# Mixture-of-experts feed-forward layers before and after causal multi-head attention

A Trainium2 kernel in raw Bass, and a series of changes to it. Each change is traced through the code, then its result is given.

The kernel keeps four batches of 1024 rows in `xs` and runs a mixture-of-experts layer, causal attention with a bias per key, and a second mixture-of-experts layer, with one program per engine in a single `Block`. In the expert layers Pool scatters normalised rows to `sorted_x` and gathers results from `sorted_y`, while PE multiplies, ACT applies `Tanh` and DVE combines. Attention takes four heads per unit through the 12 `STEPS`: PE forms `scores` in `ps_s`, ACT writes their exponentials to the double buffer `pT[s % 2]`, and `weigh` multiplies them with `vaug` into `ps_o`. A first pass, one or two units ahead, finds the row maxima that the scores subtract. Counting semaphores such as `s_s`, `s_e`, `s_pv`, `s_red` and `s_free` order the engines.

## The inputs

The reference program's inputs, by name, type and shape:

~~~text
L0_attn_x: float32 [4, 1024, 128]
L0_attn_w_qkv: float32 [128, 384]
L0_attn_w_proj: float32 [128, 128]
L0_ffn_router_w: float32 [128, 14]
L0_ffn_rms_w: float32 [14, 128]
L0_ffn_w1: float32 [14, 128, 256]
L0_ffn_w2: float32 [14, 256, 128]
L0_ffn_rms_w_s: float32 [2, 128]
L0_ffn_w1_s: float32 [2, 128, 256]
L0_ffn_w2_s: float32 [2, 256, 128]
~~~

## The kernel

This version passes the check below. Parts that the changes do not touch are left out, as marked.

~~~python
import math
from contextlib import ExitStack
import concourse.bass as bass
import numpy as np
from concourse import mybir
from concourse.alu_op_type import AluOpType as ALU
F32 = mybir.dt.float32
BF16 = mybir.dt.bfloat16
U32 = mybir.dt.uint32
I32 = mybir.dt.int32
ACT = mybir.ActivationFunctionType
AXX = mybir.AxisListType.X
P = 128
BATCH, SEQ, D = 4, 1024, 128
HEADS, DH = 16, 8
HID = 256
E_ROUTED, E_SHARED = 14, 2
EXPERTS = E_ROUTED + E_SHARED
LN_EPS, RMS_EPS, GATE_EPS = 1e-5, 1.1920929e-07, 1e-9
TILES = BATCH * SEQ // P
BT = SEQ // P
CT = 4
CHUNK = CT * P
CHUNKS = TILES // CT
HALVES = [(e, half) for e in range(E_ROUTED, EXPERTS) for half in range(2)]
NH = len(HALVES)
SHARED = NH * CHUNKS // 2
RING = 4
GROUPS = 2
GT = TILES // GROUPS
GC = CHUNKS // GROUPS
TOP_K = 2
RTILES = (TOP_K * GT * P + E_ROUTED * (P - 1)) // P
PAIRS = (RTILES + 1) // 2
RTILES = 2 * PAIRS
RS = 16
UNROLL = 4
LOOPS = (5, 2)
ROUTED = GROUPS * PAIRS
LATE = SHARED + ROUTED
BLOCK = 4
BLOCKS = GT // BLOCK
MOVES = TOP_K * GT
MOVE_SEMS = 2
SCATTERS, GATHERS = (0, 1, 4, 5), (2, 3, 6, 7)
GH = 4
UNITS = HEADS // GH
PARTS = 3
TERMS = PARTS * PARTS * DH
PASS1_ROWS = TERMS + PARTS
PASS2_ROWS = PASS1_ROWS + PARTS
HALF = 512
VW = DH + 1
MASKED = -1e30
STEPS = [(jt, max(HALF * ih, P * jt), HALF * (ih + 1) - max(HALF * ih, P * jt), ih)
         for ih in range(2) for jt in range(4 * (ih + 1))]
NS = len(STEPS)
LAST_OF_HALF = {0: 3, 1: NS - 1}
def first_pass_banks():
    banks = []
    for it in range(BT):
        if it >= 4:
            banks += [([(h, it, 0, HALF)], 0) for h in range(GH)]
        width = P * (it % 4 + 1)
        each = {1: 4, 2: 2, 3: 1, 4: 1}[it % 4 + 1]
        for h0 in range(0, GH, each):
            banks.append(([(h, it, HALF * (it // 4), width) for h in range(h0, h0 + each)], it // 4))
    return banks
BANKS = first_pass_banks()
NB = len(BANKS)
BANKS_IN = [3, 3, 3, 3, 4, 4, 3, 3, 2, 3, 4, 3]
AHEAD = 8
EARLY = sum(BANKS_IN[AHEAD:])
assert sum(BANKS_IN) == NB
def banks_at(s):
    if s < AHEAD:
        first = EARLY + sum(BANKS_IN[:s])
        return range(first, first + BANKS_IN[s]), 1
    first = sum(BANKS_IN[AHEAD:s])
    return range(first, first + BANKS_IN[s]), 2
TURN = 6
FIRST_STEPS = [(0, 0, s) for s in range(TURN)]
BODY_STEPS = ([(0, 0, s) for s in range(TURN, NS)] + [(0, g, s) for g in range(1, UNITS) for s in range(NS)]
              + [(1, 0, s) for s in range(TURN)])
LAST_STEPS = BODY_STEPS[:-TURN]
# ... lines 86 to 100 left out
NEXT_BATCHS = ("xn0", "xn1", "q0", "q1", "k0", "k1", "v0", "v1")
START = [(0, 0, 0, n) for n in (*NEXT_BATCHS, "max")]
USES = [(db, g, s, n) for db, g, s in BODY_STEPS for n in uses_at(g, s)]
USES_LAST = [(db, g, s, n) for db, g, s in LAST_STEPS for n in uses_at(g, s)
             if n not in NEXT_BATCHS and (g, s, n) != (UNITS - 1, 8, "max")]
END = [(1, 0, 1, "o1"), (1, 0, 2, "att0"), (1, 0, 3, "att1"), (1, 0, 4, "proj0"), (1, 0, 5, "proj1")]
def numbered(uses, g, s, db=0):
    return [(i, n) for i, (d, ug, us, n) in enumerate(uses) if (d, ug, us) == (db, g, s)]
SHARED_FIRST = NH
CHOOSE_AT = [5, 6, 7, 8, 9]
PLACE_AT = [11, 12, 13, 14, 15]
EXPS_AT = 7
RANKS_CHUNK = [4, 4]
RANKS_AT = 9
ADD_AT = [8, 9, 12, 13, 15, 16, 18, 19]
STATS_PAIRS = [17, 18]
NORMED_AT = 20
PROLOGUE_PAIRS = [21, 22]
STEPS_ADD_AT = [0, 0, 1, 1, 2, 3, 4, 5]
PROLOGUE_LATE = len(NEXT_BATCHS) - len(PROLOGUE_PAIRS)
LATE_ADD_AT = [8, 9, 12, 13, 15]
Q_PARTS_FROM, K_PARTS_FROM = 1, 5
POOLS_BATCH = 2
POOLS_CHUNKS = range(POOLS_BATCH * BT // CT, (POOLS_BATCH + 1) * BT // CT)
STATS_AT = [7, 8, 9, 10]
NORM_TILES = BT // len(STATS_AT)
NORMED_IN = [3, 3, 2]
def build(nc, x, x_rows, w_qkv, w_proj, router_w, rms_w, w1, w2, rms_w_s, w1_s, w2_s, alibi, out):
    ctx = ExitStack()
    with ctx:
        def sb(name, shape, dt=F32):
            return ctx.enter_context(nc.sbuf_tensor(name, shape, dt))
        def sem(name):
            return ctx.enter_context(nc.semaphore(name))
        xs = sb("xs", [P, TILES, D])
        w12 = sb("w12", [P, EXPERTS, 2 * HID])
        w1s = w12[:, :, 0:HID]
        w2s = w12[:, :, HID:2 * HID].rearrange("p e (c d) -> p e c d", d=D)
        wr = sb("wr", [P, E_ROUTED])
        rms_rows = sb("rms_rows", [EXPERTS, D])
        rms_cols = sb("rms_cols", [P, EXPERTS])
        wqkv = sb("wqkv", [P, 3 * D])
        wproj = sb("wproj", [P, D])
        ident = sb("ident", [P, P])
        identb = sb("identb", [P, P], BF16)
        maskb = sb("maskb", [P, P], BF16)
        experts_row = sb("experts_row", [P, E_ROUTED])
        minus_half = sb("minus_half", [P, GT])
        ln_eps = sb("ln_eps", [P, GT])
        one = sb("one", [P, 1])
        stats = sb("stats", [P, GT, 6])
        mv = sb("mv", [P, TILES, 2])
        var_eps = sb("var_eps", [P, GT])
        rstd = sb("rstd", [P, GT])
        ms = sb("ms", [P, GT])
        rr = sb("rr", [P, TILES])
        inv_rms = sb("inv_rms", [P, TILES])
        xT2 = [sb(f"xT{i}", [P, CHUNK]) for i in range(2)]
        work = sb("work", [P, 2 * RING, CHUNK])
        th = [work[:, i, :] for i in range(RING)]
# ... lines 161 to 187 left out
        def table(*dims, rows=P):
            at = taken[0]
            taken[0] += int(np.prod(dims))
            assert taken[0] <= 4 * SEQ
            flat = region_a[0:rows, :, :].rearrange("p a n -> p (a n)")[:, at:taken[0]]
            if len(dims) == 2:
                return flat.rearrange("p (a b) -> p a b", b=dims[1])
            return flat.rearrange("p (a b c) -> p a b c", b=dims[1], c=dims[2])
# ... lines 196 to 213 left out
        def xh_tile(t):
            return xh[:, (t + GT) % TILES, :]
# ... lines 216 to 229 left out
        ONES_ROWS = 16 * 2 * (UNITS - 1)
# ... lines 231 to 240 left out
        sorted_x = [nc.dram_tensor(f"sorted_x{i}", [RTILES * P, D], F32, kind="Internal").ap()
                    for i in range(GROUPS)]
        sorted_y = [nc.dram_tensor(f"sorted_y{i}", [RTILES * P, D], F32, kind="Internal").ap()
                    for i in range(GROUPS)]
        q_scr = nc.dram_tensor("q_scr", [5, DH, HEADS, SEQ], BF16, kind="Internal").ap()
        k_scr = nc.dram_tensor("k_scr", [PARTS, DH, HEADS, SEQ], BF16, kind="Internal").ap()
        a_scr = nc.dram_tensor("a_scr", [PARTS, HEADS, SEQ], BF16, kind="Internal").ap()
        m_scr = nc.dram_tensor("m_scr", [2, PARTS, GH, BT, P], BF16, kind="Internal").ap()
        banks = ctx.enter_context(nc.psum_tensor("banks", [P, 8, 512], F32))
# ... lines 250 to 300 left out
        def moved(first, count):
            return [(s_moved[i], 16 * (sum(n % MOVE_SEMS == i for n in range(first + count))))
                    for i in range(MOVE_SEMS) if any(n % MOVE_SEMS == i for n in range(first, first + count))]
# ... lines 304 to 309 left out
        s_alp = sem("a_bias_parts_made")
        s_ones = sem("a_ones_loaded")
        s_alw = sem("a_bias_written")
        s_alr = sem("a_bias_rows")
        s_pw = sem("a_parts_written")
        s_rows = [sem(f"a_rows_loaded{g}") for g in range(UNITS)]
        s_mp = sem("a_max_parts")
        s_mw = sem("a_max_written")
        s_mrow = sem("a_max_rows")
        s_va = sem("a_values_ready")
        s_b1 = sem("a_first_pass_bank")
        s_red = sem("a_first_pass_reduced")
        s_s = sem("a_scores")
        s_e = sem("a_probs")
        s_pv = sem("a_outputs")
        s_ot = sem("a_output_in_sbuf")
        s_max = sem("a_maxima")
        s_oz = sem("a_output_bank_zeroed")
        s_out = sem("result_written")
        block = ctx.enter_context(nc.Block())
        @block.sync
        def _(sp):
            def load_batch(b):
                sp.dma_start(xs[:, b * BT:(b + 1) * BT, :], x[:, b * BT:(b + 1) * BT, :]).then_inc(s_x[b], 16)
            sp.dma_start(al[0:HEADS, :], alibi).then_inc(s_al, 16)
            for b in range(GT // BT):
                load_batch(b)
            for dst, src in ((wr[:, :], router_w),
# ... lines 338 to 341 left out
                sp.dma_start(dst, src).then_inc(s_wsh, 16)
            for b in range(GT // BT, BATCH):
                load_batch(b)
            def fill(i):
                for at in range(0, RTILES, TILES):
                    n = min(TILES, RTILES - at)
                    sp.dma_start(sorted_x[i][at * P:(at + n) * P, :], x_rows[0:n * P, :]).then_inc(s_fill[i], 16)
            fill(0)
            for dst, src in ((w1s[:, 0:E_ROUTED, :], w1.rearrange("e d f -> d e f")),
# ... lines 351 to 356 left out
            def constant_rows():
                sp.wait_ge(s_c, 1)
                for g in range(UNITS - 1):
                    for rows in (qs[g][TERMS:PASS1_ROWS], ks[g][PASS1_ROWS:PASS2_ROWS]):
                        sp.dma_start(rows.rearrange("p h (c n) -> p (h c) n", n=P),
                                     onesb[0:PARTS, :].unsqueeze(1).to_broadcast([PARTS, GH * BT, P])
                                     ).then_inc(s_ones, 16)
            def write_bias():
                sp.wait_ge(s_alp, 1)
                sp.dma_start(a_scr.rearrange("c h n -> h c n"), ap[0:HEADS, :, :]).then_inc(s_alw, 16)
                sp.wait_ge(s_alw, 16)
                for g in range(UNITS - 1):
                    bias_rows(g)
            def bias_rows(g):
                sp.dma_start(ks[g][TERMS:PASS1_ROWS, :, :],
                             a_scr[:, g * GH:(g + 1) * GH, :]).then_inc(s_alr, 16)
# ... lines 373 to 380 left out
            def load_rows(g):
                for a in range(PARTS):
                    rows = slice(a * PARTS * DH, (a + 1) * PARTS * DH)
                    for dst, src in ((qs[g], q_scr[a:a + PARTS]), (ks[g], k_scr)):
                        sp.dma_start(dst[rows, :, :], src[:, :, g * GH:(g + 1) * GH, :].rearrange(
                            "c d h n -> (c d) h n")).then_inc(s_rows[g], 16)
            def max_rows(b, g):
                u = b * UNITS + g
                sp.wait_ge(s_mp, u + 1)
                sp.dma_start(m_scr[g % 2].rearrange("c h t p -> (h t) c p"), mp[:, :, :]).then_inc(s_mw, 16)
                sp.wait_ge(s_mw, 16 * u + 16)
                sp.dma_start(qs[g][PASS1_ROWS:PASS2_ROWS, :, :],
                             m_scr[g % 2].rearrange("c h t p -> c h (t p)")).then_inc(s_mrow, 16)
            def rows_of(b, g, before):
                sp.wait_ge(s_pv, 2 + (before * UNITS + g + 1) * NS)
                load_rows(g)
            def pairs(f):
                o = ffn[f]
                def load(r, i, k):
                    q0 = r * PAIRS + k
                    if k >= 2 or r:
                        sp.wait_ge(o.pt, UNROLL * i + q0 - 1)
                    rows = sorted_x[r].rearrange("(j t p) d -> j p t d", p=P, t=2)
                    sp.dma_start(xld[q0 % 2][:, :, :], rows[bass.ds(UNROLL * i + k, 1)].rearrange(
                        "j p t d -> (j p) t d")).then_inc(o.xl[q0 % 2], 16)
# ... lines 406 to 422 left out
            sp.wait_ge(ffn[0].add, GROUPS * BLOCKS)
            sp.wait_ge(s_ones, ONES_ROWS)
            for rows in (qs[UNITS - 1][TERMS:PASS1_ROWS], ks[UNITS - 1][PASS1_ROWS:PASS2_ROWS]):
                sp.dma_start(rows, ks[0][PASS1_ROWS:PASS2_ROWS, :, :]).then_inc(s_alr, 16)
# ... lines 427 to 446 left out
        def _(pool):
# ... lines 448 to 476 left out
            def powers(t0, n, rms):
                v = slice(t0, t0 + n)
                w = slice(0, n)
                nc.gpsimd.tensor_tensor(var_eps[:, w], mv[:, v, 1], ln_eps[:, w], ALU.add)
                pool.drain()
                nc.gpsimd.tensor_tensor(rstd[:, w], var_eps[:, w], minus_half[:, w], ALU.pow)
                pool.drain()
                if not rms:
                    return
                nc.gpsimd.tensor_tensor(ms[:, w], mv[:, v, 1], rstd[:, w], ALU.mult)
                pool.drain()
                nc.gpsimd.tensor_tensor(ms[:, w], ms[:, w], rstd[:, w], ALU.mult)
                pool.drain()
                nc.gpsimd.tensor_scalar(ms[:, w], ms[:, w], RMS_EPS, None, ALU.add)
                pool.drain()
                nc.gpsimd.tensor_tensor(rr[:, v], ms[:, w], minus_half[:, w], ALU.pow)
                pool.drain()
                nc.gpsimd.tensor_tensor(inv_rms[:, v], ms[:, w], rr[:, v], ALU.mult)
                pool.drain()
                nc.gpsimd.tensor_tensor(rr[:, v], rr[:, v], rstd[:, w], ALU.mult)
                pool.drain()
            def ffn_norms(f):
                o = ffn[f]
                for b in range(BATCH):
                    pool.wait_ge(o.mv, b + 1)
                    powers(b * BT, BT, True)
                    if b != POOLS_BATCH:
                        pool.drain().then_inc(o.rr, 1)
                        continue
                    if f:
                        pool.wait_ge(s_free, 1 + len(START) + (BATCH - 1) * len(USES) + len(USES_LAST) + len(END))
                    for c in range(b * BT // CT, (b + 1) * BT // CT):
                        for t in range(c * CT, (c + 1) * CT):
                            nc.gpsimd.tensor_scalar(xh_tile(t), xs[:, t, :], mv[:, t, 0:1], rr[:, t:t + 1],
                                                    ALU.subtract, ALU.mult)
                        pool.drain().then_inc(o.xh2, 1)
            def scatter(f, r):
                o = ffn[f]
                pool.wait_ge(o.pos, r + 1)
                pool.wait_ge(s_fill[r], 16 * -(-RTILES // TILES))
                for t in range(GT):
                    for k in range(TOP_K):
                        n = MOVES * SCATTERS[GROUPS * f + r] + TOP_K * t + k
                        if n >= MOVE_SEMS:
                            pool.wait_ge(s_moved[n % MOVE_SEMS], 16 * (n // MOVE_SEMS))
                        nc.gpsimd.indirect_dma_start(
                            out=sorted_x[r], out_offset=bass.IndirectOffsetOnAxis(ap=pos[r][:, k, t:t + 1], axis=0),
                            in_=xh_tile(r * GT + t), in_offset=None).then_inc(s_moved[n % MOVE_SEMS], 16)
            def gather(f, r):
                o = ffn[f]
                for i in range(2):
                    pool.wait_ge(o.ys[i], 16 + 16 * sum(q % 2 == i for q in range((r + 1) * PAIRS)))
                for t in range(GT):
                    for k in range(TOP_K):
                        n = MOVES * GATHERS[GROUPS * f + r] + TOP_K * t + k
                        pool.wait_ge(s_moved[n % MOVE_SEMS], 16 * (n // MOVE_SEMS))
                        nc.gpsimd.indirect_dma_start(
                            out=got[r][:, k, t, :], out_offset=None, in_=sorted_y[r],
                            in_offset=bass.IndirectOffsetOnAxis(ap=pos[r][:, k, t:t + 1], axis=0),
                            ).then_inc(s_moved[n % MOVE_SEMS], 16)
            def split(src, parts, tmp, n):
                nc.gpsimd.tensor_tensor(parts[:n, 0, :], src[:n, :], one[:n, :].to_broadcast([n, SEQ]), ALU.mult)
                pool.drain()
                nc.gpsimd.tensor_tensor(tmp[:n, :], src[:n, :], parts[:n, 0, :], ALU.subtract)
                pool.drain()
                nc.gpsimd.tensor_copy(parts[:n, 1, :], tmp[:n, :])
                pool.drain()
                nc.gpsimd.tensor_tensor(parts[:n, 2, :], tmp[:n, :], parts[:n, 1, :], ALU.subtract)
            def values(b):
                v = vst[:, :, :].rearrange("p t (h d) -> p t h d", d=DH)
                for jt in range(BT):
                    if not isinstance(b, int):
                        pool.wait_ge(s_pv, 2 + b * UNITS * NS - (BT - 1 - jt))
                    nc.gpsimd.tensor_tensor(vaug[:, jt, :, 0:DH], v[:, jt, :, :],
                                            one[:, :].unsqueeze(2).to_broadcast([P, HEADS, DH]),
                                            ALU.mult).then_inc(s_va, 1)
            def norm(b):
                pool.wait_ge(s_mv, b + 1)
                powers(0, BT, False)
                pool.drain().then_inc(s_rr, 1)
            def make_parts(b, base, names):
                at = {n: i for i, (_, _, _, n) in enumerate(names)}
                pool.wait_ge(s_free, base + at["q1"] + 2)
                pool.wait_ge(s_pw, 128 * b)
                split(qf, qp, rest, P)
                pool.drain().then_inc(s_parts, 1)
                pool.wait_ge(s_free, base + at["k1"] + 2)
                split(kf, kp, rest, P)
                pool.drain().then_inc(s_parts, 1)
            ffn_norms(0)
            scatter(0, 0)
            scatter(0, 1)
            pool.wait_ge(s_alp, 1)
            nc.gpsimd.memset(vaug[:, :, :, DH:VW], 1.0)
            pool.drain()
            gather(0, 0)
            norm(0)
            pool.wait_ge(s_free, 1 + len(START) - 1)
            values(0)
            gather(0, 1)
            with pool.Fori(0, BATCH - 1) as b:
                norm(b + 1)
                make_parts(b + 1, len(START) + b * len(USES), USES)
                pool.wait_ge(s_free, 2 + len(START) + b * len(USES) + [u[3] for u in USES].index("v1"))
                values(b + 1)
            ffn_norms(1)
            for r in range(GROUPS):
                scatter(1, r)
            for r in range(GROUPS):
                gather(1, r)
        @block.scalar
        def _(act):
            def transposed(f, i):
                o = ffn[f]
                act.wait_ge(o.xt, i + 1)
                if i < CHUNKS:
                    nc.scalar.activation(xT[i], ps_t[i % 2], ACT.Copy).then_inc(o.xts, 1)
                else:
                    act.wait_ge(o.h, LATE + NH * (i - CHUNKS - 1) if i >= CHUNKS + 2 else SHARED)
                    nc.scalar.activation(xT[i % 2], ps_t[0], ACT.Copy).then_inc(o.xts, 1)
            def exps(f, r):
                act.wait_ge(ffn[f].lgs, r + 1)
                nc.scalar.activation(ex[:, :, :], below[:, :, :], ACT.Exp).then_inc(ffn[f].ex, 1)
            def run_ffn(f, prologue=False):
                o = ffn[f]
                def tanh(n):
                    act.wait_ge(o.h, n + 1)
                    nc.scalar.activation(th[n % RING], ps_h[n % RING], ACT.Tanh, scale=0.5).then_inc(o.t, 1)
# ... lines 605 to 607 left out
                for c in range(GC, CHUNKS):
                    act.wait_ge(o.u, RING + c - GC + 1)
                    transposed(f, c)
                for n in range(SHARED_FIRST, SHARED):
# ... lines 612 to 614 left out
                def bring(r, i, k):
                    q0 = r * PAIRS + k
                    act.wait_ge(o.pt, UNROLL * i + q0 + 1)
                    act.wait_ge(o.h, SHARED + UNROLL * i + q0 - 1)
                    nc.scalar.activation(xTp[q0 % 2][:, :], ps_tp[q0 % 2][:, 0:2 * P],
                                         ACT.Copy).then_inc(o.pe, 1)
                def pair_tanh(r, i, k):
                    q0 = r * PAIRS + k
                    act.wait_ge(o.h, SHARED + UNROLL * i + q0 + 1)
                    nc.scalar.activation(th[q0 % 2], ps_h[q0 % 2], ACT.Tanh, scale=0.5).then_inc(o.t, 1)
                def out_rows(r, i, k):
                    q0 = r * PAIRS + k
                    act.wait_ge(o.used, RING + SHARED + UNROLL * i + q0 + 1)
                    act.wait_ge(o.ys[q0 % 2], 16 * (UNROLL // 2 * i + q0 // 2 + 1))
                    nc.scalar.activation(ysb[q0 % 2].rearrange("p t d -> p (t d)"),
                                         ps_y[q0 % 2][:, 0:2 * D], ACT.Copy).then_inc(o.ye, 1)
                def store(r, i, k):
                    q0 = r * PAIRS + k
                    act.wait_ge(o.ye, 2 + UNROLL * i + q0 + 1)
                    rows = sorted_y[r].rearrange("(j t p) d -> j p t d", p=P, t=2)
                    act.dma_start(rows[bass.ds(UNROLL * i + k, 1)].rearrange("j p t d -> (j p) t d"),
                                  ysb[q0 % 2][:, :, :]).then_inc(o.ys[q0 % 2], 16)
# ... lines 637 to 658 left out
                for m in range(SHARED):
# ... lines 660 to 662 left out
                    if prologue and m < PROLOGUE_LATE:
                        i = len(PROLOGUE_PAIRS) + m
                        use(None, 0, i, START[i][3])
            def use(b, base, i, name):
                if name[:-1] not in ("xn", "q", "k", "v", "att"):
                    return
                j = int(name[-1])
                cols = slice(j * 512, (j + 1) * 512)
                act.wait_ge(s_use, base + i + 1)
                if name[:-1] == "q" and b is not None:
                    act.wait_ge(s_parts, 2 * b + 2)
# ... lines 674 to 686 left out
                ins.then_inc(s_free, 1)
            def output(u, ih):
                act.wait_ge(s_pv, 2 + u * NS + LAST_OF_HALF[ih] + 1)
                nc.scalar.activation(oT[ih][:, :], ps_o, ACT.Copy).then_inc(s_ot, 1)
            def steps(b0, span, uses):
                base = len(START) + b0 * len(USES)
                before = []
                for db, g, s in span:
# ... lines 695 to 697 left out
                    for pair in range(2):
                        n = u * 2 * NS + 2 * s + pair
                        act.wait_ge(s_s, n + 1)
                        if pair == 0:
                            act.wait_ge(s_pv, u * NS + s + 1)
                        nc.scalar.activation(pT[s % 2][pair][:, :, 0:w], ps_s[pair][:, :, 0:w],
                                             ACT.Exp).then_inc(s_e, 1)
                        if pair == 1:
                            if s == LAST_OF_HALF[0] + 1:
# ... lines 707 to 729 left out
        def _(dve):
# ... lines 731 to 740 left out
            def scale_weights(experts):
                for e in experts:
                    nc.vector.tensor_scalar(w1s[:, e, :], w1s[:, e, :], rms_cols[:, e:e + 1], None, ALU.mult)
                dve.drain()
            def statistics(t0, n, to):
                for t in range(n):
                    nc.vector.bn_stats(stats[:, to % GT + t, :], xs[:, bass.ds(t0 + t, 1), :])
                dve.drain()
                for t in range(n):
                    nc.vector.bn_aggr(mv[:, to + t, :], stats[:, to % GT + t, :])
            def batch_stats(f, b):
                statistics(b * BT, BT, b * BT)
                dve.drain().then_inc(ffn[f].mv, 1)
            def chunk_normed(f, c):
                b = c * CT // BT
                dve.wait_ge(ffn[f].rr, b + 1 if b < POOLS_BATCH else b)
                for t in range(c * CT, (c + 1) * CT):
                    nc.vector.tensor_scalar(xh_tile(t), xs[:, t, :], mv[:, t, 0:1], rr[:, t:t + 1],
                                            ALU.subtract, ALU.mult)
                dve.drain().then_inc(ffn[f].xh, 1)
# ... lines 761 to 771 left out
            def run_ffn(f, prologue=False):
                o = ffn[f]
                def by_tile(a):
                    return a.rearrange("p e t -> p t e")
                def choose(r, part):
                    inv = inv_rms[:, r * GT:(r + 1) * GT]
                    if part == 0:
                        dve.wait_ge(o.lg, (r + 1) * GC)
                        nc.vector.tensor_tensor(
                            lg[:, :, :],
# ... lines 782 to 813 left out
                def flat(a):
                    return a[:, :, :].rearrange("p e t -> p (e t)")
# ... lines 816 to 872 left out
                def activations(n, slot):
                    dve.wait_ge(o.t, n + 1)
                    nc.vector.scalar_tensor_tensor(uu[slot], th[slot], 1.0, ps_h[slot],
                                                   ALU.add, ALU.mult).then_inc(o.u, 1)
                def add_shared(c, n):
                    dve.drain()
                    dve.wait_ge(o.used, RING + n)
                    rows = xs[:, c * CT:(c + 1) * CT, :]
                    nc.vector.scalar_tensor_tensor(rows, ps_y[0].rearrange("p (t d) -> p t d", t=CT), 0.25,
                                                   rows, ALU.mult, ALU.add).then_inc(o.acc, 1)
                def shared_activations(n):
                    dve.wait_ge(o.used, n + 1)
                    activations(n, n % RING)
# ... lines 886 to 906 left out
                def pair_weights(r, i, k):
# ... lines 908 to 910 left out
                    es = both % EXPERTS, both // EXPERTS
                    dve.wait_ge(o.used, RING + SHARED + UNROLL * i + q0 - UNROLL + 1)
                    for a in range(2):
                        last = nc.vector.tensor_copy(w12c[q0 % UNROLL][:, a:a + 1, :],
                                                     w12[:, bass.ds(es[a], 1), :])
                    last.then_inc(o.w1, 1)
                def pair_activations(r, i, k):
                    q0 = r * PAIRS + k
                    dve.wait_ge(o.used, RING + SHARED + UNROLL * i + q0 - 1)
                    activations(SHARED + UNROLL * i + q0, q0 % 2)
                for r in range(GROUPS):
# ... lines 922 to 974 left out
            def join_maxima(parity):
                m = nmax[parity]
                dve.drain()
                nc.vector.tensor_tensor(m[:, :, 4:8], m[:, :, 4:8], nmax1[:, :, :], ALU.min)
                dve.drain().then_inc(s_max, 1)
            def use(b, base, i, g, name, u_next):
                if name[:-1] not in ("o", "proj") and name != "max":
                    return
                dve.wait_ge(s_use, base + i + 1)
                if name == "max":
                    if u_next is not None:
# ... lines 986 to 995 left out
                elif name[0] == "o":
# ... lines 997 to 1001 left out
                    nc.vector.tensor_tensor(
                        att[:, 4 * ih:4 * ih + 4, gg * GH * DH:(gg + 1) * GH * DH
                            ].rearrange("p t (h d) -> p t h d", d=DH),
                        v[:, :, :, 0:DH], rden[:, :, :].unsqueeze(3).to_broadcast([P, 4, GH, DH]),
                        ALU.mult).then_inc(s_free, 1)
                else:
                    rows = xs[:, bass.ds(b * BT + 4 * int(name[-1]), 4), :]
                    nc.vector.tensor_tensor(rows, ps_m.rearrange("p (t d) -> p t d", t=4), rows,
                                            ALU.add).then_inc(s_free, 1)
            def first_parts(kind, part):
                src, parts = (qf, qp) if kind == "q" else (kf, kp)
                if part == 0:
                    if kind == "q":
                        dve.wait_ge(s_alw, 16)
                    dve.wait_ge(s_free, [u[3] for u in START].index(kind + "1") + 2)
                    nc.vector.tensor_copy(parts[:, 0, :], src[:, :])
                if part == 1:
# ... lines 1019 to 1026 left out
            def steps(b0, span, uses, last=False):
                base = len(START) + b0 * len(USES)
                before = []
                for db, g, s in span:
# ... lines 1031 to 1054 left out
                    if last and g == 2 and s < GC:
                        if s == 0:
                            dve.wait_ge(s_parts, 2 * BATCH)
                            dve.wait_ge(s_va, BT * BATCH)
                        chunk_normed(1, s)
                    if last and g == 3 and s == 0:
# ... lines 1061 to 1082 left out
            scale_weights(range(E_ROUTED, EXPERTS))
            dve.drain().then_inc(s_wready, 1)
            for c in range(GC):
                chunk_normed(0, c)
# ... lines 1087 to 1108 left out
        def _(pe):
# ... lines 1110 to 1112 left out
            nc.tensor.transpose(ps_t[0][:, 0:EXPERTS], rms_rows[:, :], ident[0:EXPERTS, 0:EXPERTS]
                                ).then_inc(s_rmsT, 1)
            pe.wait_ge(s_wready, 1)
            def transposes(f, i):
                o = ffn[f]
                c = i if i < CHUNKS else i - GC
                if c in POOLS_CHUNKS:
                    pe.wait_ge(o.xh2, c - POOLS_CHUNKS.start + 1)
                else:
                    pe.wait_ge(o.xh, c + 1 if c < POOLS_CHUNKS.start else c + 1 - len(POOLS_CHUNKS))
                if i >= 2:
                    pe.wait_ge(o.xts, i - 1 if i < CHUNKS else i)
                for t in range(CT):
                    last = nc.tensor.transpose(ps_t[i % 2 if i < CHUNKS else 0][:, t * P:(t + 1) * P],
                                               xh_tile(c * CT + t), ident[:, :])
                last.then_inc(o.xt, 1)
            def logits(f, c):
                pe.wait_ge(ffn[f].xts, c + 1)
                if c == GC:
                    pe.wait_ge(ffn[f].lgs, 1)
                for t in range(CT):
                    at = (c * CT + t) * RS
                    last = mm(ps_l[:, at:at + E_ROUTED], xT[c][:, t * P:(t + 1) * P],
                              wr[:, :], start=True, stop=True)
                last.then_inc(ffn[f].lg, 1)
            def head(f):
                transposes(f, 0)
                for c in range(GC):
                    if c + 1 < GC:
                        transposes(f, c + 1)
                    logits(f, c)
            def run_ffn(f, prologue=False):
                o = ffn[f]
                def hidden(n, x_from):
                    pe.wait_ge(o.u, n + 1)
                    e, half = HALVES[(n if n < SHARED else n - LATE) % NH]
                    mm(ps_h[n % RING], w1s[:, e, half * P:(half + 1) * P], x_from,
                       start=True, stop=True).then_inc(o.h, 1)
                def product(n):
                    m = n if n < SHARED else n - LATE + SHARED
                    c, (e, half) = m // NH, HALVES[m % NH]
                    if m % NH == 0 and c:
                        pe.wait_ge(o.acc, c)
                    if n == LATE:
                        pe.wait_ge(o.ye, 2 + ROUTED - 1)
                    pe.wait_ge(o.u, RING + n + 1)
                    for t in range(CT):
                        last = mm(ps_y[0][:, t * D:(t + 1) * D],
                                  uu[n % RING][:, t * P:(t + 1) * P], w2s[:, e, half, :],
                                  start=(m % NH == 0 and t == 0), stop=(m % NH == NH - 1),
                                  skip_group_check=True)
                    last.then_inc(o.used, 1)
                def ranks(r):
                    pe.wait_ge(o.cho, r + 1)
                    if r:
                        pe.wait_ge(o.pos, r)
                    c = chosen[:, :, :].rearrange("p e t -> p (e t)")
                    w = E_ROUTED * GT
                    mm(ps_r[:, 0:w], tri[:, :], c, start=True, stop=True)
                    mm(ps_r[:, 256:256 + w], onesb[:, :], c, start=True, stop=True).then_inc(o.cnt, 1)
                pe.wait_ge(s_c, 1)
                if f == 0:
                    pe.wait_ge(s_wready, 1)
                for n in range(2):
                    hidden(n, xT[n // NH])
                for n in range(SHARED_FIRST):
                    if n + 2 < SHARED_FIRST:
                        hidden(n + 2, xT[(n + 2) // NH])
                    product(n)
                for c in range(GC, CHUNKS):
                    if c == RANKS_CHUNK[f]:
                        ranks(0)
                    if c == GC + 1:
                        pe.wait_ge(o.acc, 1)
                    transposes(f, c)
                    if c > GC:
                        logits(f, c - 1)
                logits(f, CHUNKS - 1)
                for n in range(SHARED_FIRST, SHARED_FIRST + 2):
                    hidden(n, xT[n // NH])
                for n in range(SHARED_FIRST, SHARED):
                    if n + 2 < SHARED:
                        hidden(n + 2, xT[(n + 2) // NH])
                    product(n)
                    if n == RANKS_AT:
                        ranks(1)
                def pair_transposes(r, i, k):
                    q0 = r * PAIRS + k
                    pe.wait_ge(o.xl[q0 % 2], 16 * (UNROLL // 2 * i + q0 // 2 + 1))
                    if k >= 2 or r:
                        pe.wait_ge(o.pe, UNROLL * i + q0 - 1)
                    for t in range(2):
                        last = nc.tensor.transpose(ps_tp[q0 % 2][:, t * P:(t + 1) * P], xld[q0 % 2][:, t, :],
                                                   ident[:, :])
                    last.then_inc(o.pt, 1)
                def pair_hidden(r, i, k):
                    q0 = r * PAIRS + k
                    pe.wait_ge(o.pe, UNROLL * i + q0 + 1)
                    pe.wait_ge(o.w1, UNROLL * i + q0 + 1)
                    pe.wait_ge(o.u, RING + SHARED + UNROLL * i + q0 - 1)
                    for half in range(2):
                        for a in range(2):
# ... lines 1215 to 1219 left out
                def pair_products(r, i, k):
                    q0 = r * PAIRS + k
                    pe.wait_ge(o.ye, UNROLL * i + q0 + 1)
                    pe.wait_ge(o.u, RING + SHARED + UNROLL * i + q0 + 1)
                    for a in range(2):
                        for half in range(2):
# ... lines 1226 to 1232 left out
                pe.wait_ge(o.pos, GROUPS)
                pe.wait_ge(o.u, RING + SHARED)
                pe.wait_ge(o.acc, GC)
                for r in range(GROUPS):
                    pair_transposes(r, 0, 0)
# ... lines 1238 to 1258 left out
                for m in range(SHARED):
# ... lines 1260 to 1264 left out
                    if m + 2 < SHARED:
                        if (m + 2) % NH == 0:
                            pe.wait_ge(o.xts, CHUNKS + (m + 2) // NH + 1)
                        hidden(LATE + m + 2, xT[(m + 2) // NH % 2])
                    product(LATE + m)
            def first_pass(u, b, g, n):
# ... lines 1271 to 1275 left out
                pe.wait_ge(s_red, u * NB + n + 1)
                for j, (h, it, j0, w) in enumerate(pieces):
                    dst = ps_1[n % 2][:, j * w:(j + 1) * w]
                    diagonal = j0 + w == (it + 1) * P
                    last = mm(dst, qs[g][0:PASS1_ROWS, h, it * P:(it + 1) * P],
                              ks[g][0:PASS1_ROWS, h, j0:j0 + w], start=True, stop=not diagonal)
                    if diagonal:
                        last = mm(dst[:, w - P:w], identb[:, :], maskb[:, :], start=False, stop=True)
                last.then_inc(s_b1, 1)
            def scores(u, g, s, pair):
                jt, i0, w, ih = STEPS[s]
                pe.wait_ge(s_e, u * 2 * NS + 2 * s + pair + 1)
                for j in range(2):
                    h = 2 * pair + j
                    diagonal = i0 == jt * P
                    last = mm(ps_s[pair][:, j, 0:w], ks[g][:, h, jt * P:(jt + 1) * P],
                              qs[g][:, h, i0:i0 + w], start=True, stop=not diagonal)
                    if diagonal:
                        last = mm(ps_s[pair][:, j, 0:P], maskb[:, :], identb[:, :], start=False, stop=True)
                last.then_inc(s_s, 1)
            def weigh(u, b, g, s):
                jt, i0, w, ih = STEPS[s]
                if jt == 0:
                    pe.wait_ge(s_ot, 2 * u + ih + 1)
                if g == 0 and s <= LAST_OF_HALF[0] or g == 0 and jt > LAST_OF_HALF[0]:
                    pe.wait_ge(s_va, BT * b + jt + 1)
                pe.wait_ge(s_e, 2 + u * 2 * NS + 2 * s + 2)
                for h in range(GH):
                    last = mm(ps_o[32 * h:32 * h + VW, i0 - HALF * ih:HALF],
                              vaug[:, jt, g * GH + h, :], pT[s % 2][h // 2][:, h % 2, 0:w],
                              start=(jt == 0), stop=(s == LAST_OF_HALF[ih]))
                last.then_inc(s_pv, 1)
            def use(b, base, i, name, u, g):
                kind, j = (name, 0) if name == "max" else (name[:-1], int(name[-1]))
                cols = slice(512 * j, 512 * (j + 1))
                if kind == "xn" and j == 0:
                    pe.wait_ge(s_xn, b + 1)
                if kind == "max":
                    pe.wait_ge(s_max, u + 1)
                if kind == "o":
                    pe.wait_ge(s_ot, 1 + 2 * u + j + 1)
                pe.wait_ge(s_free, base + i + 1)
                if kind in ("xn", "att"):
                    src = xn if kind == "xn" else att
# ... lines 1320 to 1322 left out
                elif kind in ("q", "k"):
                    at = 0 if kind == "q" else D
                    last = mm(ps_m, wqkv[:, at:at + D], xnT[:, cols], start=True, stop=True)
                elif kind in ("v", "proj"):
# ... lines 1327 to 1338 left out
            def steps(b0, span, uses, last=False):
                base = len(START) + b0 * len(USES)
                for db, g, s in span:
# ... lines 1342 to 1362 left out
                    for i, name in numbered(uses, g, s, db):
                        if name == "max":
                            use(0, base, i, name, u + 1, g + 1)
                        elif name in ("o0", "o1"):
                            use(0, base, i, name, u if name == "o0" else u - 1, 0)
                        else:
                            use(b + 1, base, i, name, 0, 0)
                    weigh(u, b, g, s)
                    for n in todo[3:]:
                        first_pass(u + ahead, bb, gb, n)
            head(0)
            run_ffn(0, True)
            pe.wait_ge(s_oz, 1)
            pe.wait_ge(s_alr, 16 * (UNITS - 1))
            pe.wait_ge(s_ones, ONES_ROWS)
            pe.wait_ge(ffn[0].acc, CHUNKS)
            pe.wait_ge(ffn[0].u, RING + LATE + SHARED)
            for n in range(NB):
                first_pass(0, 0, 0, n)
            use(0, 0, len(START) - 1, "max", 0, 0)
            for n in range(EARLY):
                first_pass(1, 0, 1, n)
            pe.wait_ge(s_mrow, 16)
            scores(0, 0, 0, 0)
            scores(0, 0, 0, 1)
            steps(0, FIRST_STEPS, [])
            with pe.Fori(0, BATCH - 1) as b:
                steps(b, BODY_STEPS, USES)
            steps(BATCH - 1, LAST_STEPS, USES_LAST, True)
            for i, (_, _, _, name) in enumerate(END):
                use(0, len(START) + (BATCH - 1) * len(USES) + len(USES_LAST), i, name,
                    BATCH * UNITS - 1, 0)
                if i == 0:
                    pe.wait_ge(s_red, 2 + BATCH * UNITS * NB)
                    pe.wait_ge(s_e, 2 + 2 * BATCH * UNITS * NS)
                if i < GC:
                    transposes(1, i)
# ... lines 1400 to 1402 left out
def kernel(L0_attn_x, L0_attn_w_qkv, L0_attn_w_proj, L0_ffn_router_w, L0_ffn_rms_w, L0_ffn_w1,
# ... lines 1404 to 1412 left out
    for name, a in (("x", L0_attn_x), ("w_qkv", L0_attn_w_qkv), ("w_proj", L0_attn_w_proj),
# ... lines 1414 to 1418 left out
        aps.append(nc.dram_tensor(name, a.shape, mybir.dt.from_np(a.dtype), kind="ExternalInput").ap())
    out = nc.dram_tensor("out", (BATCH, SEQ, D), F32, kind="ExternalOutput").ap()
    def by_tile(a):
        return a.rearrange("b (t p) d -> p (b t) d", p=P)
# ... lines 1423 to 1426 left out
~~~

## The check

Each version is built for the chip and then run in the instruction-level simulator with its race detector on. The run must end, and the outputs must be finite and agree with the reference within bounds. A version can fail by a data race (a PSUM bank conflict among them), a semaphore race, a deadlock, NaN or inf, wrong values, a read of memory that it has not written, or a refusal by the build. The simulator fills memory that was never written with NaN and refuses most reads of bytes that still belong to an earlier tile.

## Change 1, to the kernel above

This one passes the check and is taken as given; a later change starts from it.

~~~diff
--- before.py
+++ after.py
@@ -56,6 +56,9 @@
          for ih in range(2) for jt in range(4 * (ih + 1))]
 NS = len(STEPS)
 LAST_OF_HALF = {0: 3, 1: NS - 1}
+DIAGONAL = [s for s, (jt, i0, w, ih) in enumerate(STEPS) if i0 == P * jt]
+CAPPED = ([(1, s) for s in DIAGONAL if s < 4] + [(2, s) for s in DIAGONAL if s >= 4]
+          + [(3, s) for s in DIAGONAL])
 def first_pass_banks():
     banks = []
     for it in range(BT):
@@ -144,6 +147,7 @@
         ident = sb("ident", [P, P])
         identb = sb("identb", [P, P], BF16)
         maskb = sb("maskb", [P, P], BF16)
+        seen_probs = sb("seen_probs", [P, 2 * len(CAPPED)])
         experts_row = sb("experts_row", [P, E_ROUTED])
         minus_half = sb("minus_half", [P, GT])
         ln_eps = sb("ln_eps", [P, GT])
@@ -321,6 +325,7 @@
         s_red = sem("a_first_pass_reduced")
         s_s = sem("a_scores")
         s_e = sem("a_probs")
+        s_cap = sem("a_probs_capped")
         s_pv = sem("a_outputs")
         s_ot = sem("a_output_in_sbuf")
         s_max = sem("a_maxima")
@@ -495,9 +500,9 @@
                 pool.drain()
                 nc.gpsimd.tensor_tensor(rr[:, v], rr[:, v], rstd[:, w], ALU.mult)
                 pool.drain()
-            def ffn_norms(f):
+            def ffn_norms(f, batches=range(BATCH)):
                 o = ffn[f]
-                for b in range(BATCH):
+                for b in batches:
                     pool.wait_ge(o.mv, b + 1)
                     powers(b * BT, BT, True)
                     if b != POOLS_BATCH:
@@ -542,9 +547,19 @@
                 nc.gpsimd.tensor_copy(parts[:n, 1, :], tmp[:n, :])
                 pool.drain()
                 nc.gpsimd.tensor_tensor(parts[:n, 2, :], tmp[:n, :], parts[:n, 1, :], ALU.subtract)
-            def values(b):
+            def capped(b, g, s):
+                u = b * UNITS + g
+                for pair in range(2):
+                    pool.wait_ge(s_e, 2 + u * 2 * NS + 2 * s + pair + 1)
+                    block = pT[s % 2][pair][:, :, 0:P]
+                    if not isinstance(b, int):
+                        at = 2 * CAPPED.index((g, s)) + pair
+                        nc.gpsimd.tensor_tensor(seen_probs[:, at:at + 1], one[:, :], one[:, :], ALU.mult)
+                    nc.gpsimd.affine_select(out=block, in_=block, compare_op=ALU.is_ge, fill=0.0, base=0,
+                                            pattern=[[0, 2], [1, P]], channel_multiplier=-1).then_inc(s_cap, 1)
+            def values(b, tiles=range(BT)):
                 v = vst[:, :, :].rearrange("p t (h d) -> p t h d", d=DH)
-                for jt in range(BT):
+                for jt in tiles:
                     if not isinstance(b, int):
                         pool.wait_ge(s_pv, 2 + b * UNITS * NS - (BT - 1 - jt))
                     nc.gpsimd.tensor_tensor(vaug[:, jt, :, 0:DH], v[:, jt, :, :],
@@ -576,10 +591,24 @@
             gather(0, 1)
             with pool.Fori(0, BATCH - 1) as b:
                 norm(b + 1)
+                for s in DIAGONAL[:4]:
+                    capped(b, 1, s)
                 make_parts(b + 1, len(START) + b * len(USES), USES)
+                for s in DIAGONAL[4:]:
+                    capped(b, 2, s)
+                for s in DIAGONAL[:4]:
+                    capped(b, 3, s)
                 pool.wait_ge(s_free, 2 + len(START) + b * len(USES) + [u[3] for u in USES].index("v1"))
-                values(b + 1)
-            ffn_norms(1)
+                values(b + 1, range(0, 3))
+                for s in DIAGONAL[4:]:
+                    capped(b, 3, s)
+                    values(b + 1, range(s - 5, s - 4))
+                values(b + 1, range(7, 8))
+            for g, s in CAPPED:
+                if (g, s) == (2, DIAGONAL[4]):
+                    ffn_norms(1, range(POOLS_BATCH))
+                capped(BATCH - 1, g, s)
+            ffn_norms(1, range(POOLS_BATCH, BATCH))
             for r in range(GROUPS):
                 scatter(1, r)
             for r in range(GROUPS):
@@ -1300,6 +1329,8 @@
                 if g == 0 and s <= LAST_OF_HALF[0] or g == 0 and jt > LAST_OF_HALF[0]:
                     pe.wait_ge(s_va, BT * b + jt + 1)
                 pe.wait_ge(s_e, 2 + u * 2 * NS + 2 * s + 2)
+                if (g, s) in CAPPED:
+                    pe.wait_ge(s_cap, 2 * len(CAPPED) * b + 2 * CAPPED.index((g, s)) + 2)
                 for h in range(GH):
                     last = mm(ps_o[32 * h:32 * h + VW, i0 - HALF * ih:HALF],
                               vaug[:, jt, g * GH + h, :], pT[s % 2][h // 2][:, h % 2, 0:w],
~~~

## Change 2, on top of change 1

~~~diff
--- before.py
+++ after.py
@@ -1316,7 +1316,7 @@
                 pe.wait_ge(s_e, u * 2 * NS + 2 * s + pair + 1)
                 for j in range(2):
                     h = 2 * pair + j
-                    diagonal = i0 == jt * P
+                    diagonal = i0 == jt * P and (g, s) not in CAPPED
                     last = mm(ps_s[pair][:, j, 0:w], ks[g][:, h, jt * P:(jt + 1) * P],
                               qs[g][:, h, i0:i0 + w], start=True, stop=not diagonal)
                     if diagonal:
~~~

The change drops the `maskb` product from `scores` for the steps in `CAPPED`, which leaves the causal mask of those steps to Pool's `affine_select`. Two things are to be checked: whether the select's pattern keeps exactly the entries of `pT` whose query is not before its key, and whether scores exponentiated without the mask leave nothing non-finite in what `weigh` reads.

The product in `scores` takes a key tile of `ks` as its stationary operand, so partition p is key `jt * P` + p and column c is query `i0` + c. In every step of `DIAGONAL`, `i0` equals `jt * P`, so query minus key is c − p. `pattern=[[0, 2], [1, P]]` with `channel_multiplier=-1` and `base=0` evaluates c − p for both heads, and `ALU.is_ge` keeps c ≥ p. Columns from 128 on belong to queries after the whole tile. Diagonal steps outside `CAPPED`, those of unit 0 included, keep the `maskb` product.

`first_pass` still adds `maskb`, so the subtracted maximum covers permitted keys only and kept exponentials stay near or under 1. A dropped entry can be large, but the select stores `fill=0.0` in its place instead of scaling it. `weigh` waits for `s_cap` at 32b + 2·index + 2, and Pool's sixteen calls per batch follow the order of `CAPPED` with two increments each. By the Trainium skill's "GPSIMD Engine Reference", completion means the data has landed in SBUF, so PE reads the zeros.

Verdict: it passes the check.

Result: the version passed the check.

## Change 3, on top of change 2

~~~diff
--- before.py
+++ after.py
@@ -147,7 +147,7 @@
         ident = sb("ident", [P, P])
         identb = sb("identb", [P, P], BF16)
         maskb = sb("maskb", [P, P], BF16)
-        seen_probs = sb("seen_probs", [P, 2 * len(CAPPED)])
+        seen_probs = sb("seen_probs", [P, 1])
         experts_row = sb("experts_row", [P, E_ROUTED])
         minus_half = sb("minus_half", [P, GT])
         ln_eps = sb("ln_eps", [P, GT])
@@ -500,9 +500,9 @@
                 pool.drain()
                 nc.gpsimd.tensor_tensor(rr[:, v], rr[:, v], rstd[:, w], ALU.mult)
                 pool.drain()
-            def ffn_norms(f, batches=range(BATCH)):
+            def ffn_norms(f):
                 o = ffn[f]
-                for b in batches:
+                for b in range(BATCH):
                     pool.wait_ge(o.mv, b + 1)
                     powers(b * BT, BT, True)
                     if b != POOLS_BATCH:
@@ -553,8 +553,7 @@
                     pool.wait_ge(s_e, 2 + u * 2 * NS + 2 * s + pair + 1)
                     block = pT[s % 2][pair][:, :, 0:P]
                     if not isinstance(b, int):
-                        at = 2 * CAPPED.index((g, s)) + pair
-                        nc.gpsimd.tensor_tensor(seen_probs[:, at:at + 1], one[:, :], one[:, :], ALU.mult)
+                        nc.gpsimd.tensor_tensor(seen_probs[:, :], one[:, :], one[:, :], ALU.mult)
                     nc.gpsimd.affine_select(out=block, in_=block, compare_op=ALU.is_ge, fill=0.0, base=0,
                                             pattern=[[0, 2], [1, P]], channel_multiplier=-1).then_inc(s_cap, 1)
             def values(b, tiles=range(BT)):
@@ -605,10 +604,8 @@
                     values(b + 1, range(s - 5, s - 4))
                 values(b + 1, range(7, 8))
             for g, s in CAPPED:
-                if (g, s) == (2, DIAGONAL[4]):
-                    ffn_norms(1, range(POOLS_BATCH))
                 capped(BATCH - 1, g, s)
-            ffn_norms(1, range(POOLS_BATCH, BATCH))
+            ffn_norms(1)
             for r in range(GROUPS):
                 scatter(1, r)
             for r in range(GROUPS):
~~~

The change shrinks `seen_probs` to one column that every in-loop `capped` call writes, and runs the whole of `ffn_norms(1)` after the last batch's `capped` calls. Two things are to be checked: whether the repeated Pool writes of one `seen_probs` column are free of a race, and whether the last batch's `capped` calls can finish before `ffn_norms(1)` raises `o.rr`.

Inside the `Fori` loop `b` is no `int`, so `capped` writes `seen_probs[:, :]` for pair 0 and again for pair 1. Between the two writes stand the `affine_select`, which only raises `s_cap`, and a wait on `s_e`. Pool never waits on `s_cap`, there is no `pool.drain()` between them, and `s_e` comes from ACT, whose pair 1 `Exp` waits for PE's `s_s`. By the Trainium skill's "GPSIMD Engine Reference", consecutive Pool instructions are no barrier. The second write of the column is therefore unordered against the first, already at unit 1, step 0 of the first trip, and the race detector rejects it. A chip would not be harmed: each core writes its own 16 partitions, both writes store 1.0, and nothing reads them.

The second place is a further fault. In the last batch DVE's `chunk_normed(1, 0)` at unit 2, step 0 waits for `o.rr`, which `ffn_norms(1)` raises only after `capped` of (2, 8), and that needs PE steps fed by DVE's reductions. This circle closes after the loop has ended, so the race is met first.

Verdict: it fails with a data race.

Result: the version failed with a data race.

~~~text
RaceCondition: Single-core race (core 0)
WRITE(seen_probs) without proper synchronization with prior op WRITE(seen_probs) which is Pool instruction #205, but this WRITE is only synchronized with Pool instructions through #204.
Prior Instruction I-1209 :  PL TensorTensor wait:S[a_probs]>=R[Pool_tmp_1206] out=[dt.float32@seen_probs_set:[[1, 128], [1, 1]]] in=[dt.float32@one_set:[[1, 128], [1, 1]], dt.float32@one_set:[[1, 128], [1, 1]]] op=AluOpType.mult 
Current Instruction I-1214 :  PL TensorTensor wait:S[a_probs]>=R[Pool_tmp_1211] out=[dt.float32@seen_probs_set:[[1, 128], [1, 1]]] in=[dt.float32@one_set:[[1, 128], [1, 1]], dt.float32@one_set:[[1, 128], [1, 1]]] op=AluOpType.mult 
~~~

## Change 4, to the kernel above

~~~diff
--- before.py
+++ after.py
@@ -1182,15 +1182,15 @@
                 for c in range(GC, CHUNKS):
                     if c == RANKS_CHUNK[f]:
                         ranks(0)
-                    if c == GC + 1:
-                        pe.wait_ge(o.acc, 1)
                     transposes(f, c)
                     if c > GC:
                         logits(f, c - 1)
                 logits(f, CHUNKS - 1)
-                for n in range(SHARED_FIRST, SHARED_FIRST + 2):
-                    hidden(n, xT[n // NH])
-                for n in range(SHARED_FIRST, SHARED):
+                if f == 0:
+                    pe.wait_ge(s_wready, 1)
+                hidden(0, xT[0])
+                hidden(1, xT[0])
+                for n in range(SHARED):
                     if n + 2 < SHARED:
                         hidden(n + 2, xT[(n + 2) // NH])
                     product(n)
@@ -1374,7 +1374,6 @@
             run_ffn(0, True)
             pe.wait_ge(s_oz, 1)
             pe.wait_ge(s_alr, 16 * (UNITS - 1))
-            pe.wait_ge(s_ones, ONES_ROWS)
             pe.wait_ge(ffn[0].acc, CHUNKS)
             pe.wait_ge(ffn[0].u, RING + LATE + SHARED)
             for n in range(NB):
~~~

The change makes PE's second shared loop start at half 0 after all transposes and logits, and removes the waits on `o.acc` before `transposes` and on `s_ones` before `first_pass`. Two things are to be checked: whether `o.h` and `o.used` rise as often as ACT and DVE count on, and whether the rows loaded under `s_ones` have landed before `first_pass` reads them.

`SHARED` is 16 and `SHARED_FIRST` is 4. PE has by then raised `o.h` and `o.used` four times, and the second loop now repeats n = 0 to 15, making 20. ACT goes on at n = 4, so its count of 5 on `o.h` is met by half 0 again: wrong data.

`s_alr` at 48 is reached by the three `bias_rows` loads alone and counts none of the 96 of `ONES_ROWS`; whether a wait still covers the constant rows that `first_pass` reads depends on lines left out.

The fault that is met first comes earlier in PE's program. `add_shared` for chunk 0 reads `ps_y[0]` once `product(3)` has brought `o.used` to 8. PE meanwhile reaches `transposes(f, 5)`, which writes `ps_t[1]`. `ps_h` (four), `ps_t` (two), `ps_y[0]`, `ps_l` and `ps_r` are nine views of a bank or nearly a bank each in eight banks, so some share, and the deleted `pe.wait_ge(o.acc, 1)` kept exactly this write behind exactly that read. The waits left in `transposes` count Pool's `o.xh2` and ACT's `o.xts`. PE's write and DVE's read of one bank are unordered and can meet, which the Trainium skill's "PSUM — Partial Sum Buffer" calls a collision.

Verdict: it fails with a data race.

Result: the version failed with a data race.

~~~text
PsumBankConflict: PSUM bank conflict (core 0): DVE READ(banks) and the earlier PE WRITE(banks) both use PSUM bank 4, partitions 0-31, and nothing orders them: the earlier instruction is PE instruction #63 and engine DVE is only synchronized with PE instructions through #55. Two engines may not access one 2048-byte PSUM bank within the same 32-partition quadrant at the same time, reads included and whether or not their bytes overlap (here partitions 0-127 on PE and 0-127 on DVE): the bank is one single-ported RAM per partition and the hardware does not arbitrate. On trn2 the NEFF runs to completion and NRT reports TRAINIUM_NC_ERROR_TYPE_PSUM_COLLISION (NRT_EXEC_COMPLETED_WITH_ERR, code 1004), a colliding read can return corrupted data and a colliding Activation or DVE write is mostly dropped; measured for every pairing of a PE write, an Activation read or write and a DVE read or write in one block, clean across quadrants and across banks. Order the two with a semaphore wait, or put them on different banks. (neuron-cc's scheduler fences such pairs, in a pass concourse does not run; Tile serializes the accesses to each PSUM bank.)
[cut]
~~~
